# A change to a kernel

A Trainium2 kernel in raw Bass. Each change is traced through the code before it is run; then its result is given, and at the end why.

## The inputs

The reference program's inputs, by name, type and shape:

~~~text
L0_attn_tokens: float32 [4, 1024, 256]
L0_attn_qkv_w: float32 [768, 256]
L0_attn_qkv_b: float32 [768]
L0_attn_out_w: float32 [256, 256]
L0_attn_out_b: float32 [256]
L0_ffn_gate_w: float32 [256, 8]
L0_ffn_w1: float32 [8, 256, 1024]
L0_ffn_w2: float32 [8, 1024, 256]
L0_ffn_w3: float32 [8, 256, 1024]
L0_c: float32 [4, 256]
L0_wmod: float32 [256, 1536]
~~~

## The kernel

This version passes the check below. Parts that the changes do not touch are left out, as marked.

~~~python
from contextlib import ExitStack
import concourse.bass as bass
from concourse import mybir
F32 = mybir.dt.float32
F16 = mybir.dt.float16
ALU = mybir.AluOpType
ACT = mybir.ActivationFunctionType
AX = mybir.AxisListType
P = 128
B, S, D = 4, 1024, 256
H, HD = 16, 16
KD = D // P
TPB = S // P
NT = B * TPB
PAIRS = H // 2
HV = 2 * HD + 1
# ... lines 17 to 22 left out
CREDIT = 1
NORM_CAP = 1e12
SCALE = HD ** -0.5
E, F = 8, 1024
FC = F // P
ROWS = 256
RC = ROWS // P
BLOCKS = (2 * B * S + E * (ROWS - 1)) // ROWS
JITTER = 0.01
# ... lines 32 to 37 stand in the diff
    mod_dram = nc.dram_tensor("mod_dram", (B, 6 * D), F32, kind="Internal").ap()
    x1_dram = nc.dram_tensor("x1_dram", (B * S, D), F32, kind="Internal").ap()
    h2_dram = nc.dram_tensor("h2_dram", (B * S, D), F32, kind="Internal").ap()
    xs_dram = nc.dram_tensor("xs_dram", (BLOCKS * ROWS, D), F32, kind="Internal").ap()
# ... lines 42 to 50 stand in the diff
        def sem(name):
            return ctx.enter_context(nc.semaphore(name))
        modB = sb("modB", [P, B, 2, D])
        idn = sb("idn", [P, P])
# ... lines 55 to 57 left out
        wo = sb("wo", [P, KD, D])
        wog = sb("wog", [P, B, KD, D])
        ob = sb("ob", [P, D])
        gob = sb("gob", [P, B, D])
        rp = sb("rp", [P, TPB, 2, HD])
        ct = sb("ct", [P, KD, B])
        ce = sb("ce", [P, KD, B])
        cs = sb("cs", [P, KD, B])
        modT = sb("modT", [P, 2, KD, B])
        xA = sb("xA", [P, 2, D])
        xC = sb("xC", [P, 2, D])
        mod = sb("mod", [B, 6 * D])
        sgn = sb("sgn", [B, 2, D])
        eps = sb("eps", [P, 1])
        mhalf = sb("mhalf", [P, 2 * H])
# ... lines 73 to 79 left out
        qk = sb("qk", [P, 2 * H, HD])
        rc = sb("rc", [P, 2 * H, HD])
        rs_ = sb("rs_", [P, 2 * H, HD])
        ss = sb("ss", [P, 2 * H])
        inv = sb("inv", [P, 2 * H])
# ... lines 85 to 87 left out
        EX = sb("EX", [P, 4, S])
        PH = sb("PH", [P, 4, S], F16)
        PL = sb("PL", [P, 4, S], F16)
        wm = EX[:, 0:3, :].rearrange("p a n -> p (a n)").rearrange("p (k n) -> p k n", k=KD)
        gaB = EX[:, 3, :].rearrange("p (b d) -> p b d", b=B)
        QT = sb("QT", [P, 2, S], F16)
        KT = sb("KT", [P, 2, S], F16)
        orec = sb("orec", [P, 2, TPB])
        osum = sb("osum", [P, 2, TPB, HD])
        AT = sb("AT", [P, 2, TPB, D])
        aS = sb("aS", [P, D])
        aT = sb("aT", [P, KD, P])
        xg = sb("xg", [P, D])
# ... lines 101 to 113 stand in the diff
        s_xA = [sem(f"s_xA{u}") for u in range(2)]
        s_xC = [sem(f"s_xC{u}") for u in range(2)]
# ... lines 116 to 132 stand in the diff
        a_qk_ps = sem("a_qk_ps")
        a_v_ps = sem("a_v_ps")
        a_qk = sem("a_qk")
        a_vps = sem("a_vps")
        a_v = sem("a_v")
        a_rope = sem("a_rope")
        a_ss = sem("a_ss")
        a_inv = sem("a_inv")
        a_split = sem("a_split")
# ... lines 142 to 153 left out
        c_at_ps = sem("c_at_ps")
        c_at = sem("c_at")
        c_proj = sem("c_proj")
        c_xg = sem("c_xg")
        c_x1 = sem("c_x1")
        c_step = sem("c_step")
        c_var = sem("c_var")
        c_pool = sem("c_pool")
        c_rstd = sem("c_rstd")
        c_xn = sem("c_xn")
        c_h2 = sem("c_h2")
        c_st = [sem(f"c_st{u}") for u in range(2)]
        c_h2T_ps = sem("c_h2T_ps")
        c_h2T = sem("c_h2T")
        c_lg_ps = sem("c_lg_ps")
        c_lg = sem("c_lg")
        x_v = x.rearrange("b (t p) d -> p (b t) d", p=P)
# ... lines 171 to 189 stand in the diff
                            body(stages, u, it * 2 + (r0 + u), it * 2 + (t0 + u), it * 2 + (b0 + u), it * 2 + (c0 + u))
        def wait_split(eng, j, b, before):
            if j in LO_POOL:
# ... lines 193 to 206 stand in the diff
            sp.dma_start(ob[:], out_b.rearrange("(a n) -> a n", a=1).to_broadcast([P, D])).then_inc(s_w, 16)
            sp.dma_start(idn[:], ident).then_inc(s_w, 16)
            sp.dma_start(idn16[:], ident16).then_inc(s_w, 16)
            sp.dma_start(rp[:], rope).then_inc(s_w, 16)
            sp.dma_start(gw[:], gate_w.rearrange("(k p) e -> p k e", p=P)).then_inc(s_w, 16)
            sp.wait_ge(mod_ready, 6)
            sp.dma_start(mod_dram, mod[:]).then_inc(s_modb, 16)
            sp.wait_ge(s_modb, 16)
# ... lines 215 to 221 stand in the diff
                if "C" in stages:
                    sp.wait_ge(c_xg, c + 1)
                    sp.dma_start(xC[:, u:u + 1, :], x_v[:, bass.ds((c + 2) % NT, 1), :]).then_inc(s_xC[u], 16)
# ... lines 225 to 238 stand in the diff
            nc.scalar.activation(ce[:], ct[:], ACT.Exp, scale=-1.0).then_inc(silu_exp, 1)
            def turned(u, t, i):
                act.wait_ge(t_ps, t * 4 + (i + 1))
                half = slice(i // 2 * 512, (i // 2 + 1) * 512)
                nc.scalar.copy((QT, KT)[i % 2][:, u, half], psM[i % 2][:]).then_inc((t_q, t_k)[i % 2], 1)
            def body(stages, u, r, t, b, c):
# ... lines 245 to 250 stand in the diff
                        act.wait_ge(b_scores, b * STEPS + (j + 1))
                        wait_split(act, (j - 4) % STEPS, b, int(j < 4))
                        exp = nc.scalar.activation(EX[:, j % 4, :], psS[j % 2][:], ACT.Exp, scale=SCALE)
# ... lines 254 to 257 left out
                    if j == 0 and "C" in stages:
                        act.wait_ge(c_at_ps, c + CREDIT)
                        act.wait_ge(b_o, (c // TPB + 1) * (2 * PAIRS) + 2)
# ... lines 261 to 266 stand in the diff
                            ins = nc.scalar.activation(hTA[:, k, :], psM[0][:, k * P:(k + 1) * P], ACT.Identity,
                                                       bias=modT[:, 0, k, bat], scale=modT[:, 1, k, bat])
                        ins.then_inc(a_hT, 1)
                    if j == 3 and "C" in stages:
                        act.wait_ge(c_at_ps, c + 1 + CREDIT)
                        nc.scalar.copy(aT[:].rearrange("p k t -> p (k t)"), psM[1][:, 0:D]).then_inc(c_at, 1)
# ... lines 273 to 286 stand in the diff
        @block.gpsimd
        def _(pool):
# ... lines 289 to 303 stand in the diff
                    pool.wait_ge(c_x1, c + CREDIT)
                    nc.gpsimd.tensor_tensor(xg[:], xC[:, u, :],
# ... lines 306 to 312 stand in the diff
                    pool.wait_ge(a_qk, r + 1 + CREDIT)
                    pool.wait_ge(a_split, r * 2 + 2)
                    nc.gpsimd.tensor_tensor(rc[:], qk[:], cos, ALU.mult)
                    nc.gpsimd.tensor_tensor(rs_[:, :, 0::2], qk[:, :, 1::2], sine[:, :, 0::2], ALU.mult)
# ... lines 317 to 319 left out
                if "L" in stages:
                    pool.wait_ge(a_step, (r + 2) * 4 + 4)
                    nc.gpsimd.tensor_tensor(veA[:], mvA[:, 1:2], eps[:], ALU.add).then_inc(a_pool, 1)
                    pool.wait_ge(a_pool, r + 3)
                    nc.gpsimd.tensor_tensor(rsA[:], veA[:], mhalf[:, 0:1], ALU.pow).then_inc(a_rstd, 1)
# ... lines 325 to 345 stand in the diff
            phases(pool, body)
        @block.vector
        def _(dve):
            dve.wait_ge(silu_exp, 1)
            nc.vector.tensor_scalar(ce[:], ce[:], 1.0, None, ALU.add).then_inc(silu_done, 1)
            dve.wait_ge(silu_done, 1)
            nc.vector.reciprocal(ce[:], ce[:]).then_inc(silu_done, 1)
# ... lines 353 to 384 stand in the diff
                nc.vector.tensor_tensor(t[:, 2:3], st[:, 1:2], st[:, 4:5], ALU.subtract).then_inc(step, 1)
                dve.wait_ge(step, i * per + 2)
                nc.vector.tensor_scalar(mv[:, 0:1], t[:, 0:1], 0.5, None, ALU.mult)
                nc.vector.scalar_tensor_tensor(out=t[:, 2:3], in0=t[:, 2:3], scalar=0.25, in1=t[:, 2:3],
                                               op0=ALU.mult, op1=ALU.mult).then_inc(step, 1)
                dve.wait_ge(step, i * per + 3)
                nc.vector.scalar_tensor_tensor(out=mv[:, 1:2], in0=t[:, 1:2], scalar=1.0 / D, in1=t[:, 2:3],
# ... lines 392 to 399 stand in the diff
                        nc.vector.tensor_copy(vt[:, :, 0:HD], vA[:]).then_inc(a_v, 1)
                        dve.wait_ge(a_v, r * 2 + 1)
                        nc.vector.tensor_tensor(vt[:, :, HD:2 * HD], vA[:], vt[:, :, 0:HD], ALU.subtract).then_inc(a_v, 1)
# ... lines 403 to 416 left out
                    if j == 5 and "C" in stages:
                        dve.wait_ge(c_proj, c + 1)
                        dve.wait_ge(c_xg, c + 1)
                        dve.wait_ge(c_st[u], 32 * (c // 2) + 32)
# ... lines 421 to 427 stand in the diff
                    if j == 7 and "A" in stages:
                        dve.wait_ge(a_qk_ps, r + 2)
                        if "R" in stages:
# ... lines 431 to 441 stand in the diff
                        dve.wait_ge(a_norm, r + 1)
                        for part in range(2):
                            for q in range(2):
                                dst = QK[:, bass.ds((r // TPB) % 2, 1), bass.ds(r % TPB, 1), q, :, :, :].rearrange(
# ... lines 446 to 478 left out
        def _(pe):
# ... lines 480 to 483 left out
            for free in (a_hT, a_vps, a_qk, c_at, c_x1, c_at_ps, c_h2T, c_lg):
                pe.sem_inc(free, CREDIT)
            pe.sem_inc(b_o, 2)
# ... lines 487 to 504 stand in the diff
                        continue
                    i = order.index(me)
                    for back in range(1, len(order) + 1):
                        prev = order[(i - back) % len(order)]
                        new = 0 if back > i else 1
# ... lines 510 to 517 stand in the diff
                            return
            def scores(u, j):
                kt, hh = j // 2, j % 2
                rows = slice(64 * hh, 64 * hh + 64)
                for q in range(QCH):
                    mm = nc.tensor.matmul(psS[j % 2][:, q * 512:(q + 1) * 512], KT[rows, u, kt * P:(kt + 1) * P],
# ... lines 524 to 549 left out
            def body(stages, u, r, t, b, c):
                if stages == "first":
                    pe.wait_ge(a_vps, TPB + 1 + CREDIT)
                    pe.wait_ge(a_qk, TPB + 1 + CREDIT)
                    for i in range(4):
                        if i >= 2:
                            pe.wait_ge((t_q, t_k)[i % 2], 1)
# ... lines 557 to 564 stand in the diff
                        pe.wait_ge(a_xn, r + 2)
                        free_bank("hT", stages, r, t, c)
                        for k in range(KD):
                            mm = nc.tensor.transpose(psM[0][:, k * P:(k + 1) * P], xnA[:, k * P:(k + 1) * P], idn[:])
                        mm.then_inc(a_hT_ps, 1)
                    if j == 2 and "B" in stages:
                        pe.wait_ge(t_k, b * 2 + 2)
                    if j == 2 and "C" in stages:
                        pe.wait_ge(c_copy, c + 1)
                        free_bank("at", stages, r, t, c)
                        for k in range(KD):
                            mm = nc.tensor.transpose(psM[1][:, k * P:(k + 1) * P], aS[:, k * P:(k + 1) * P], idn[:])
                        mm.then_inc(c_at_ps, 1)
                    if j == 3 and "A" in stages:
                        pe.wait_ge(a_hT, r + 2 + CREDIT)
                        for k in range(KD):
                            mm = nc.tensor.matmul(psM[0][:, 0:D], hTA[:, k, :], wqkv[:, k, 2 * D:3 * D],
# ... lines 582 to 590 left out
                    if j == 6 and "A" in stages:
                        free_bank("qk", stages, r, t, c)
                        for k in range(KD):
# ... lines 594 to 608 stand in the diff
                    if "T" in stages and j in T_AT:
                        turn(stages, r, t, c, T_AT.index(j))
                    if "B" not in stages:
# ... lines 612 to 625 left out
def experts(nc, w1, w2, w3, ident, below, counts, mod_dram, x1_dram, h2_dram, xs_dram, ys_dram, LG, out):
    with ExitStack() as ctx:
        def sb(name, shape, dt=F32):
            return ctx.enter_context(nc.sbuf_tensor(name, shape, dt))
        def sem(name):
            return ctx.enter_context(nc.semaphore(name))
        NE = [P, NT, E]
# ... lines 633 to 639 stand in the diff
        key = sb("key", NE)
        hot = sb("hot", [P, 2, NT, E])
        both = sb("both", NE)
# ... lines 643 to 650 left out
        mult = sb("mult", [P, 2, NT])
        posf = sb("posf", [P, 2, NT])
        pos = sb("pos", [P, 2, NT], mybir.dt.uint32)
        ge = sb("ge", [P, E, 16])
        nblk = sb("nblk", [P, E])
        first = sb("first", [P, 4, E])
# ... lines 657 to 659 left out
        wf = sb("wf", [P, 2, 3, KD * F])
# ... lines 661 to 666 left out
        hf = sb("hf", [P, 2, GU, ROWS])
# ... lines 668 to 675 stand in the diff
        psY = [ctx.enter_context(nc.psum_tensor(f"psY{i}", [P, RC, D], F32)) for i in range(2)]
# ... lines 677 to 684 stand in the diff
# ... lines 685 to 689 left out
        s_w = [sem(f"s_w{u}") for u in range(2)]
# ... lines 691 to 701 left out
# ... lines 702 to 710 stand in the diff
        chunks = (KD, KD, FC)
        W2 = 2
        ys_v = ys_dram.rearrange("(g p) d -> p g d", p=P)
        xs_v = xs_dram.rearrange("(g p) d -> p g d", p=P)
# ... lines 715 to 722 left out
        def _(sp):
            sp.dma_start(bel[:], below).then_inc(s_in, 16)
            sp.dma_start(cnt[:], counts).then_inc(s_in, 16)
            sp.dma_start(eye[:], ident).then_inc(s_in, 16)
# ... lines 727 to 734 stand in the diff
                sp.wait_ge(w_lo, i * 3 + 3)
                for n in range(3):
                    c = chunks[n]
                    sp.dma_start(wf[:, u, n, :].rearrange("p (c f) -> p c f", c=c), w_v[n][:, bass.ds(e * c, c), :]).then_inc(s_w[u], 16)
                sp.wait_ge(r_sent, 2 * NT * 16)
                sp.wait_ge(m_xT_ps, i + 1)
                sp.dma_start(xr[:, u, :, :], xs_v[:, bass.ds(i * RC, RC), :]).then_inc(s_xr[u], 16)
            blocks(sp, body)
# ... lines 743 to 751 stand in the diff
# ... lines 752 to 763 left out
            def body(u, i, more):
                for p in range(STEPS_E):
                    act.wait_ge(m_gu, i * STEPS_E + (p + 1))
                    act.wait_ge(m_hf, i * STEPS_E + (p + 1))
                    nc.scalar.activation(sg[:, p % 2, :, :], psG[p % 2][:, :, 0, :], ACT.Silu, scale=1.0 / WS).then_inc(m_sg, 1)
                    if more and p < 3:
                        split_w(1 - u, i + 1, p)
                if more:
                    split_x(1 - u, i + 1)
                act.wait_ge(m_y_ps, i + 3)
                act.wait_ge(s_ys[u], 16 * (i // 2) + 16)
                nc.scalar.activation(yr[:, u, :, :], psY[u][:], ACT.Copy, scale=1.0 / WS).then_inc(m_y, 1)
                act.wait_ge(m_y, i + 3)
                act.dma_start(ys_v[:, bass.ds(i * RC, RC), :], yr[:, u, :, :]).then_inc(s_ys[u], 16)
            blocks(act, body)
            act.wait_ge(s_ys[0], 16 * (BLOCKS // 2 + 2))
            act.wait_ge(s_ys[1], 16 * (BLOCKS // 2 + 1))
# ... lines 781 to 787 stand in the diff
                    nc.gpsimd.indirect_dma_start(xs_dram, bass.IndirectOffsetOnAxis(ap=pos[:, n, t:t + 1], axis=0),
                                                 H2[:, t, :], None).then_inc(r_sent, 16)
            def body(u, i, more):
                for p in range(STEPS_E):
                    pool.wait_ge(m_hh, i * STEPS_E + (p + 1))
                    nc.gpsimd.tensor_tensor(hl[:, u, p * GU:(p + 1) * GU, :], hf[:, p % 2, :, :],
                                            hh[:, u, p * GU:(p + 1) * GU, :], ALU.subtract).then_inc(m_hl, 1)
            blocks(pool, body)
# ... lines 796 to 806 stand in the diff
            def link(ins):
                steps[0] += 1
                ins.then_inc(r_step, 1)
# ... lines 810 to 816 stand in the diff
                src = (LG, lg2)[n]
# ... lines 818 to 885 left out
            def body(u, i, more):
                for p in range(STEPS_E):
                    dve.wait_ge(m_sg, i * STEPS_E + (p + 1))
                    dve.wait_ge(m_hl, i * STEPS_E + (p + 1))
                    nc.vector.scalar_tensor_tensor(out=hf[:, p % 2, :, :], in0=psG[p % 2][:, :, 1, :], scalar=1.0 / WS,
                                                   in1=sg[:, p % 2, :, :], op0=ALU.mult, op1=ALU.mult).then_inc(m_hf, 1)
                    if p == 0:
                        dve.wait_ge(m_y_ps, i + 1)
                    dve.wait_ge(m_hf, i * STEPS_E + (p + 3))
                    nc.vector.tensor_copy(hh[:, u, p * GU:(p + 1) * GU, :], hf[:, p % 2, :, :]).then_inc(m_hh, 1)
                    if more and p > 0:
                        split_w(1 - u, i + 1, p - 1)
                if more:
                    split_x(1 - u, i + 1)
# ... lines 900 to 917 stand in the diff
# ... lines 918 to 935 left out
            def body(u, i, more):
                pe.wait_ge(m_xT, i + 1)
                pe.wait_ge(w_lo, i * 3 + (2 + 6))
                for p in range(STEPS_E):
                    pe.wait_ge(m_hf, i * STEPS_E + (p + 1))
                    for g in range(GU):
                        f = p * GU + g
                        for n in range(2):
                            for k in range(KD):
                                for a, b in HALVES:
                                    mm = nc.tensor.matmul(psG[p % 2][:, g, n, :], (wh, wl)[a][:, u, n, k * F + f * P:k * F + (f + 1) * P],
                                                          (xh, xl)[b][:, u, k, :], start=(k == 0 and (a, b) == (0, 0)),
                                                          stop=(k == KD - 1 and (a, b) == HALVES[-1]), skip_group_check=True)
                    mm.then_inc(m_gu, 1)
                if more:
                    turn(1 - u, i + 1)
                pe.wait_ge(m_y, i + 1)
                pe.wait_ge(w_lo, i * 3 + (3 + 6))
                for f in range(FC):
                    if f % GU == 0:
                        pe.wait_ge(m_hl, i * STEPS_E + (f // GU + 1 + 2))
                    for r in range(RC):
                        for a, b in HALVES:
                            mm = nc.tensor.matmul(psY[u][:, r, :], (hh, hl)[a][:, u, f, r * P:(r + 1) * P],
                                                  (wh, wl)[b][:, u, W2, f * D:(f + 1) * D],
                                                  start=(f == 0 and r == 0 and (a, b) == (0, 0)), stop=(f == FC - 1), skip_group_check=True)
                mm.then_inc(m_y_ps, 1)
# ... lines 963 to 967 left out
    pos = np.arange(S, dtype=np.float32)
    freq = (np.float32(1.0) / np.float32(2500) ** (np.arange(HD // 2, dtype=np.float32) / np.float32(HD // 2))).astype(np.float32)
    theta = pos[:, None] * freq[None, :]
    rope = np.stack([np.repeat(np.cos(theta), 2, axis=1),
                     np.stack([-np.sin(theta), np.sin(theta)], axis=2).reshape(S, HD)], axis=1)
    rope = np.ascontiguousarray(rope.reshape(TPB, P, 2, HD).transpose(1, 0, 2, 3)).astype(np.float32)
# ... lines 974 to 1001 left out
~~~

## The check

Each version is built for the chip and then run in the instruction-level simulator with its race detector on. The run must end, and the outputs must be finite and agree with the reference within bounds. A version can fail by a data race, a semaphore race, a deadlock, NaN or inf, wrong values, a read of memory that it has not written, or a refusal by the build. The simulator fills memory that was never written with NaN and refuses most reads of bytes that still belong to an earlier tile. The race detector takes semaphore waits and drains, with what follows from them, as order. Queue order serves between TensorE's matmuls and transposes, except in the row-tile case below; on another engine it does not order a compute instruction's write after an earlier compute instruction's read, whatever the distance. It also counts as data races, when nothing orders them, two engines on one PSUM bank and 32-partition quadrant, reads included; two matmuls from different row tiles of one tiling mode into one bank and quadrant; and two Pool instructions in which different Q7 cores both read or both write the same 16 partitions, the cores being counted from each operand's start partition. A wait on an engine's compute instruction covers its earlier compute instructions. Most reads of SBUF or PSUM bytes last written under another tensor's name are refused, padding included.

## Change 1, to the kernel above

~~~diff
--- before.py
+++ after.py
@@ -32,6 +32,7 @@
 LOWEST = -3.0e38
 GU = 2
 STEPS_E = FC // GU
+YA, YO = 8, 4
 WS = 64.0
 SA, CA, GA, SB, CB, GB = range(6)
 def adaln(nc, x, qkv_wT, qkv_b, out_wT, out_b, cT, wmod, gate_w, w1, w2, w3, ident, ident16, rope, below, counts, out):
@@ -42,9 +43,9 @@
     ys_dram = nc.dram_tensor("ys_dram", (BLOCKS * ROWS, D), F32, kind="Internal").ap()
     with ExitStack() as whole:
         LG = whole.enter_context(nc.sbuf_tensor("LG", [P, NT, E], F32))
-        attention(nc, x, qkv_wT, qkv_b, out_wT, out_b, cT, wmod, gate_w, ident, ident16, rope, mod_dram, x1_dram, h2_dram, LG)
+        attention(nc, x, qkv_wT, qkv_b, out_wT, out_b, cT, wmod, gate_w, ident, ident16, rope, mod_dram, x1_dram, h2_dram, xs_dram, LG)
         experts(nc, w1, w2, w3, ident, below, counts, mod_dram, x1_dram, h2_dram, xs_dram, ys_dram, LG, out)
-def attention(nc, x, qkv_wT, qkv_b, out_wT, out_b, cT, wmod, gate_w, ident, ident16, rope, mod_dram, x1_dram, h2_dram, LG):
+def attention(nc, x, qkv_wT, qkv_b, out_wT, out_b, cT, wmod, gate_w, ident, ident16, rope, mod_dram, x1_dram, h2_dram, xs_dram, LG):
     with ExitStack() as ctx:
         def sb(name, shape, dt=F32):
             return ctx.enter_context(nc.sbuf_tensor(name, shape, dt))
@@ -101,13 +102,14 @@
         x1 = sb("x1", [P, 2, D])
         bnC = sb("bnC", [P, 6])
         dfC = sb("dfC", [P, 3])
-        mvC = sb("mvC", [P, 2])
+        mvC = sb("mvC", [P, 2, 2])
         veC = sb("veC", [P, 1])
-        rsC = sb("rsC", [P, 1])
+        rsC = sb("rsC", [P, 2, 1])
         xnC = sb("xnC", [P, D])
         h2 = sb("h2", [P, 2, D])
         h2T = sb("h2T", [P, KD, P])
         gw = sb("gw", [P, KD, E])
+        zero = sb("zero", [P, D])
         psS = [ctx.enter_context(nc.psum_tensor(f"psS{i}", [P, S], F32)) for i in range(2)]
         psO = [ctx.enter_context(nc.psum_tensor(f"psO{i}", [P, TPB, 64], F32)) for i in range(2)]
         psM = [ctx.enter_context(nc.psum_tensor(f"psM{i}", [P, 512], F32)) for i in range(2)]
@@ -116,17 +118,20 @@
         s_w = sem("s_w")
         s_modw = sem("s_modw")
         s_modb = sem("s_modb")
+        s_zero = sem("s_zero")
         setup = sem("setup")
         silu_exp = sem("silu_exp")
         silu_done = sem("silu_done")
         mod_ps = sem("mod_ps")
         mod_ready = sem("mod_ready")
+        mod_t = sem("mod_t")
         a_step = sem("a_step")
         a_rstd = sem("a_rstd")
         a_pool = sem("a_pool")
         a_turn = sem("a_turn")
         a_norm = sem("a_norm")
         a_sq = sem("a_sq")
+        a_root = sem("a_root")
         a_xn = sem("a_xn")
         a_hT_ps = sem("a_hT_ps")
         a_hT = sem("a_hT")
@@ -171,19 +176,28 @@
         PHASES = [("LAR", 0, 0, 0, 0, TPB // 2),
                   ("t", 0, 0, 0, 0, 1),
                   ("LARTB", TPB, 1, 0, 0, PAIRS // 2),
-                  ("LARTBC", 2 * TPB, PAIRS + 1, PAIRS, 0, PAIRS),
-                  ("TBC", 0, 3 * PAIRS + 1, 3 * PAIRS, 2 * TPB, PAIRS // 2 - 1),
-                  ("tBC", 0, 4 * PAIRS - 1, 4 * PAIRS - 2, 3 * TPB - 2, 1),
-                  ("C", 0, 0, 0, 3 * TPB, TPB // 2)]
+                  ("LARTBCD", 2 * TPB, PAIRS + 1, PAIRS, 0, PAIRS),
+                  ("TBCD", 0, 3 * PAIRS + 1, 3 * PAIRS, 2 * TPB, PAIRS // 2 - 1),
+                  ("tBCD", 0, 4 * PAIRS - 1, 4 * PAIRS - 2, 3 * TPB - 2, 1),
+                  ("c", 0, 0, 0, 3 * TPB, 0)]
+        def ahead(stages, c, u):
+            return (c - 1, 1 - u) if "E" in stages else (c, u)
         def phases(eng, body):
             body("L", 0, -2, 0, 0, 0)
             body("LA", 1, -1, 0, 0, 0)
             for stages, r0, t0, b0, c0, n in PHASES:
                 if stages == "t":
                     body("first", 0, 0, 0, 0, 0)
+                elif stages == "c":
+                    body("C", 0, 0, 0, 0, c0)
+                    with eng.Fori(0, TPB // 2 - 1) as it:
+                        for u in (1, 0):
+                            body("CDE", u, 0, 0, 0, it * 2 + (c0 + 2 - u))
+                    body("CDE", 1, 0, 0, 0, NT - 1)
+                    body("DE", 0, 0, 0, 0, NT)
                 elif n == 1:
-                    body("TBC", 0, r0, t0, b0, c0)
-                    body("BC", 1, r0 + 1, t0 + 1, b0 + 1, c0 + 1)
+                    body("TBCD", 0, r0, t0, b0, c0)
+                    body("BCD", 1, r0 + 1, t0 + 1, b0 + 1, c0 + 1)
                 else:
                     with eng.Fori(0, n) as it:
                         for u in range(2):
@@ -193,14 +207,15 @@
                 eng.wait_ge(p_split, (b + (1 - before)) * len(LO_POOL) + (LO_POOL.index(j) + 1))
             else:
                 eng.wait_ge(b_split, (b + (1 - before)) * len(LO_DVE) + (LO_DVE.index(j) + 1))
+        def mod_bank(n):
+            return psO[n][0:B].rearrange("b t n -> b (t n)") if n < 2 else psS[1][0:B, 0:512]
         block = ctx.enter_context(nc.Block())
         @block.sync
         def _(sp):
             sp.dma_start(ct[:], cT.rearrange("(k p) b -> p k b", p=P)).then_inc(s_modw, 16)
-            sp.dma_start(wm[:], wmod.rearrange("(k p) n -> p k n", p=P)).then_inc(s_modw, 16)
             for u in range(2):
                 sp.dma_start(xA[:, u, :], x_v[:, u, :]).then_inc(s_xA[u], 16)
-                sp.dma_start(xC[:, u, :], x_v[:, u, :]).then_inc(s_xC[u], 16)
+            sp.dma_start(wm[:], wmod.rearrange("(k p) n -> p k n", p=P)).then_inc(s_modw, 16)
             sp.dma_start(wqkv[:], qkv_wT.rearrange("(k p) n -> p k n", p=P)).then_inc(s_w, 16)
             sp.dma_start(wo[:], out_wT.rearrange("(k p) n -> p k n", p=P)).then_inc(s_w, 16)
             sp.dma_start(qkvb[:], qkv_b.rearrange("(a n) -> a n", a=1).to_broadcast([P, 3 * D])).then_inc(s_w, 16)
@@ -215,7 +230,13 @@
             m6 = mod_dram.rearrange("(a b) (s d) -> a b s d", a=1, s=6)
             sp.dma_start(gaB, m6[:, :, GA, :].to_broadcast([P, B, D])).then_inc(s_modb, 16)
             sp.dma_start(modB[:], m6[:, :, SB:CB + 1, :].to_broadcast([P, B, 2, D])).then_inc(s_modb, 16)
+            for u in range(2):
+                sp.dma_start(xC[:, u, :], x_v[:, u, :]).then_inc(s_xC[u], 16)
             def body(stages, u, r, t, b, c):
+                if stages == "first":
+                    sp.wait_ge(setup, 4)
+                    sp.dma_start(xs_dram.rearrange("(g p) d -> p g d", p=P),
+                                 zero[:].rearrange("p (a d) -> p a d", a=1).to_broadcast([P, BLOCKS * RC, D])).then_inc(s_zero, 16)
                 if "L" in stages:
                     sp.wait_ge(a_xn, r + 3)
                     sp.dma_start(xA[:, u:u + 1, :], x_v[:, bass.ds((r + 4) % NT, 1), :]).then_inc(s_xA[u], 16)
@@ -225,14 +246,17 @@
                     sp.wait_ge(c_x1, c + 1 + CREDIT)
                     sp.dma_start(x1_dram.rearrange("(g p) d -> p g d", p=P)[:, bass.ds(c, 1), :],
                                  x1[:, u:u + 1, :]).then_inc(c_st[u], 16)
-                    sp.wait_ge(c_h2, c * 2 + 2)
-                    sp.dma_start(h2_dram.rearrange("(g p) d -> p g d", p=P)[:, bass.ds(c, 1), :],
-                                 h2[:, u:u + 1, :]).then_inc(c_st[u], 16)
+                if "D" in stages:
+                    d, v = ahead(stages, c, u)
+                    sp.wait_ge(c_h2, d * 2 + 2)
+                    sp.dma_start(h2_dram.rearrange("(g p) d -> p g d", p=P)[:, bass.ds(d, 1), :],
+                                 h2[:, v:v + 1, :]).then_inc(c_st[v], 16)
             phases(sp, body)
             for u in range(2):
                 sp.wait_ge(c_st[u], 32 * NT // 2 + 32)
                 sp.wait_ge(s_xA[u], 16 * (NT // 2 + 2))
                 sp.wait_ge(s_xC[u], 16 * (NT // 2 + 1))
+            sp.wait_ge(s_zero, 16)
         @block.scalar
         def _(act):
             act.wait_ge(s_modw, 32)
@@ -245,6 +269,7 @@
                 if stages == "first":
                     for i in range(4):
                         turned(0, 0, i)
+                    act.wait_ge(setup, 6)
                     return
                 for j in range(STEPS):
                     if "B" in stages:
@@ -261,6 +286,8 @@
                         nc.scalar.copy(aS[:], AT[:, bass.ds((c // TPB) % 2, 1), bass.ds(c % TPB, 1), :]
                                        .rearrange("p a t d -> p (a t d)")).then_inc(c_copy, 1)
                     if j == 2 and "A" in stages:
+                        if stages == "LA":
+                            act.wait_ge(mod_t, 1)
                         act.wait_ge(a_hT_ps, r + 2)
                         bat = bass.ds((r + 1) // TPB % B, 1)
                         for k in range(KD):
@@ -273,14 +300,18 @@
                     if j == 4 and "R" in stages:
                         act.wait_ge(a_rope, r + 1)
                         nc.scalar.activation(rs_[:], rc[:], ACT.Square).then_inc(a_sq, 1)
-                    if j == 12 and "C" in stages:
-                        act.wait_ge(c_h2T_ps, c + 1)
+                    if j == 8 and "R" in stages and "B" not in stages:
+                        act.wait_ge(a_ss, r + 1)
+                        nc.scalar.sqrt(ss[:], ss[:]).then_inc(a_root, 1)
+                    if j == 12 and "D" in stages:
+                        act.wait_ge(c_h2T_ps, ahead(stages, c, u)[0] + 1)
                         nc.scalar.copy(h2T[:].rearrange("p k t -> p (k t)"), psM[1][:, 0:D]).then_inc(c_h2T, 1)
                     if "T" in stages and j - 1 in T_AT:
                         turned((u + 1) % 2, t, T_AT.index(j - 1))
-                if "C" in stages:
-                    act.wait_ge(c_lg_ps, c + 1)
-                    nc.scalar.copy(LG[:, bass.ds(c, 1), :].rearrange("p a e -> p (a e)"), psM[0][:, 0:E]).then_inc(c_lg, 1)
+                if "D" in stages:
+                    d = ahead(stages, c, u)[0]
+                    act.wait_ge(c_lg_ps, d + 1)
+                    nc.scalar.copy(LG[:, bass.ds(d, 1), :].rearrange("p a e -> p (a e)"), psM[0][:, 0:E]).then_inc(c_lg, 1)
                 if "T" in stages:
                     turned((u + 1) % 2, t, 3)
             phases(act, body)
@@ -289,15 +320,32 @@
             nc.gpsimd.memset(mhalf[:], -0.5).then_inc(setup, 1)
             nc.gpsimd.memset(eps[:], LN_EPS).then_inc(setup, 1)
             nc.gpsimd.memset(V[:, :, :, :, 2 * HD:HV], 1.0).then_inc(setup, 1)
-            pool.wait_ge(setup, 3)
-            pool.wait_ge(s_w, 16 * 8)
-            pool.wait_ge(s_modb, 48)
+            nc.gpsimd.memset(zero[:], 0.0).then_inc(setup, 1)
+            pool.wait_ge(setup, 4)
             def low(b, i):
                 j = LO_POOL[i]
                 pool.wait_ge(b_exp, b * STEPS + (j + 1))
                 pool.wait_ge(b_pv, b * STEPS + (j + 1))
                 nc.gpsimd.tensor_tensor(PL[:, j % 4, :], EX[:, j % 4, :], PH[:, j % 4, :], ALU.subtract).then_inc(p_split, 1)
+            def rms(u, c):
+                pool.wait_ge(c_step, c * 4 + 4)
+                nc.gpsimd.tensor_tensor(veC[:], mvC[:, u, 1:2], eps[:], ALU.add).then_inc(c_pool, 1)
+                pool.wait_ge(c_pool, c + 1)
+                nc.gpsimd.tensor_tensor(rsC[:, u, :], veC[:], mhalf[:, 0:1], ALU.pow).then_inc(c_rstd, 1)
+            def scaled(v, d):
+                bat = bass.ds(d // TPB, 1)
+                pool.wait_ge(c_xn, d + 1)
+                pool.wait_ge(c_st[v], 32 * (d // 2) + 32)
+                nc.gpsimd.tensor_tensor(h2[:, v, :], xnC[:], modB[:, bat, 1, :].rearrange("p a d -> p (a d)"),
+                                        ALU.mult).then_inc(c_h2, 1)
+                pool.wait_ge(c_h2, d * 2 + 1)
+                nc.gpsimd.tensor_tensor(h2[:, v, :], h2[:, v, :], modB[:, bat, 0, :].rearrange("p a d -> p (a d)"),
+                                        ALU.add).then_inc(c_h2, 1)
             def body(stages, u, r, t, b, c):
+                if stages == "first":
+                    pool.wait_ge(setup, 6)
+                    pool.wait_ge(s_modb, 48)
+                    return
                 if "C" in stages:
                     cbat = c // TPB
                     pool.wait_ge(s_xC[u], 16 * (c // 2) + 16)
@@ -306,7 +354,9 @@
                                             gob[:, bass.ds(cbat, 1), :].rearrange("p a d -> p (a d)"), ALU.add).then_inc(c_xg, 1)
                 if "B" in stages:
                     low(b, 0)
-                if "R" in stages:
+                if "E" in stages:
+                    scaled(*ahead(stages, c, u)[::-1])
+                if "R" in stages and "B" in stages:
                     tile = r % TPB
                     cos = rp[:, bass.ds(tile, 1), 0, :].to_broadcast([P, 2 * H, HD])
                     sine = rp[:, bass.ds(tile, 1), 1, :].to_broadcast([P, 2 * H, HD])
@@ -325,21 +375,12 @@
                 if "B" in stages:
                     low(b, 1)
                 if "C" in stages:
-                    pool.wait_ge(c_step, c * 4 + 4)
-                    nc.gpsimd.tensor_tensor(veC[:], mvC[:, 1:2], eps[:], ALU.add).then_inc(c_pool, 1)
-                    pool.wait_ge(c_pool, c + 1)
-                    nc.gpsimd.tensor_tensor(rsC[:], veC[:], mhalf[:, 0:1], ALU.pow).then_inc(c_rstd, 1)
-                if "R" in stages:
+                    rms(u, c)
+                if "R" in stages and "B" in stages:
                     pool.wait_ge(a_ss, r + 1)
                     nc.gpsimd.tensor_tensor(inv[:], ss[:], mhalf[:], ALU.pow).then_inc(a_inv, 1)
-                if "C" in stages:
-                    pool.wait_ge(c_xn, c + 1)
-                    pool.wait_ge(c_st[u], 32 * (c // 2) + 32)
-                    nc.gpsimd.tensor_tensor(h2[:, u, :], xnC[:], modB[:, bass.ds(cbat, 1), 1, :].rearrange("p a d -> p (a d)"),
-                                            ALU.mult).then_inc(c_h2, 1)
-                    pool.wait_ge(c_h2, c * 2 + 1)
-                    nc.gpsimd.tensor_tensor(h2[:, u, :], h2[:, u, :], modB[:, bass.ds(cbat, 1), 0, :].rearrange("p a d -> p (a d)"),
-                                            ALU.add).then_inc(c_h2, 1)
+                if "D" in stages and "E" not in stages:
+                    scaled(u, c)
                 if "B" in stages:
                     for i in range(2, len(LO_POOL)):
                         low(b, i)
@@ -353,32 +394,33 @@
             dve.wait_ge(silu_done, 2)
             nc.vector.tensor_tensor(cs[:], ct[:], ce[:], ALU.mult).then_inc(silu_done, 1)
             dve.wait_ge(mod_ps, 1)
-            for n in range(3):
-                ins = nc.vector.tensor_copy(mod[:, n * 512:(n + 1) * 512], (psM[0], psM[1], psS[1])[n][0:B, 0:512])
             nc.vector.tensor_copy(modT[:, 0, :, :], psS[0][:, 0:KD * B].rearrange("p (k b) -> p k b", k=KD))
             nc.vector.tensor_scalar(modT[:, 1, :, :], psS[0][:, KD * B:2 * KD * B].rearrange("p (k b) -> p k b", k=KD),
-                                    1.0, None, ALU.add).then_inc(mod_ready, 1)
-            dve.wait_ge(mod_ready, 1)
-            m6 = mod[:].rearrange("b (s d) -> b s d", s=6)
-            nc.vector.tensor_scalar(sgn[:], m6[:, GA::3, :], 0.0, 2.0, ALU.is_ge, ALU.mult).then_inc(mod_ready, 1)
-            nc.vector.tensor_scalar(m6[:, CA::3, :], m6[:, CA::3, :], 1.0, None, ALU.add)
-            dve.wait_ge(mod_ready, 2)
-            nc.vector.tensor_scalar(sgn[:], sgn[:], -1.0, None, ALU.add).then_inc(mod_ready, 1)
-            dve.wait_ge(mod_ready, 3)
-            nc.vector.tensor_tensor(m6[:, GA::3, :], m6[:, GA::3, :], sgn[:], ALU.mult).then_inc(mod_ready, 1)
-            dve.wait_ge(mod_ready, 4)
-            nc.vector.tensor_scalar(m6[:, GA::3, :], m6[:, GA::3, :], 0.25, None, ALU.max).then_inc(mod_ready, 1)
-            dve.wait_ge(mod_ready, 5)
-            nc.vector.tensor_tensor(m6[:, GA::3, :], m6[:, GA::3, :], sgn[:], ALU.mult).then_inc(mod_ready, 1)
-            dve.wait_ge(s_modb, 48)
-            dve.wait_ge(s_w, 16 * 8)
-            dve.wait_ge(setup, 3)
-            for b in range(B):
-                for k in range(KD):
-                    nc.vector.tensor_tensor(wog[:, b, k, :], wo[:, k, :], gaB[:, b, :], ALU.mult)
-                ins = nc.vector.tensor_tensor(gob[:, b, :], ob[:], gaB[:, b, :], ALU.mult)
-            ins.then_inc(setup, 2)
-            dve.wait_ge(setup, 5)
+                                    1.0, None, ALU.add).then_inc(mod_t, 1)
+            def mod_rows():
+                dve.wait_ge(mod_ps, 2)
+                for n in range(3):
+                    ins = nc.vector.tensor_copy(mod[:, n * 512:(n + 1) * 512], mod_bank(n))
+                ins.then_inc(mod_ready, 1)
+                dve.wait_ge(mod_ready, 1)
+                m6 = mod[:].rearrange("b (s d) -> b s d", s=6)
+                nc.vector.tensor_scalar(sgn[:], m6[:, GA::3, :], 0.0, 2.0, ALU.is_ge, ALU.mult).then_inc(mod_ready, 1)
+                nc.vector.tensor_scalar(m6[:, CA::3, :], m6[:, CA::3, :], 1.0, None, ALU.add)
+                dve.wait_ge(mod_ready, 2)
+                nc.vector.tensor_scalar(sgn[:], sgn[:], -1.0, None, ALU.add).then_inc(mod_ready, 1)
+                dve.wait_ge(mod_ready, 3)
+                nc.vector.tensor_tensor(m6[:, GA::3, :], m6[:, GA::3, :], sgn[:], ALU.mult).then_inc(mod_ready, 1)
+                dve.wait_ge(mod_ready, 4)
+                nc.vector.tensor_scalar(m6[:, GA::3, :], m6[:, GA::3, :], 0.25, None, ALU.max).then_inc(mod_ready, 1)
+                dve.wait_ge(mod_ready, 5)
+                nc.vector.tensor_tensor(m6[:, GA::3, :], m6[:, GA::3, :], sgn[:], ALU.mult).then_inc(mod_ready, 1)
+            def gates():
+                dve.wait_ge(s_modb, 48)
+                for b in range(B):
+                    for k in range(KD):
+                        nc.vector.tensor_tensor(wog[:, b, k, :], wo[:, k, :], gaB[:, b, :], ALU.mult)
+                    ins = nc.vector.tensor_tensor(gob[:, b, :], ob[:], gaB[:, b, :], ALU.mult)
+                ins.then_inc(setup, 2)
             def variance(step, i, per, st, mv, t):
                 dve.wait_ge(step, i * per + 1)
                 nc.vector.tensor_tensor(t[:, 0:2], st[:, 1:3], st[:, 4:6], ALU.add)
@@ -392,8 +434,24 @@
                                                op0=ALU.mult, op1=ALU.add).then_inc(step, 1)
             def body(stages, u, r, t, b, c):
                 if stages == "first":
+                    gates()
                     return
+                if stages == "LA":
+                    mod_rows()
+                    dve.wait_ge(s_w, 16 * 8)
+                    dve.wait_ge(setup, 4)
                 for j in range(STEPS):
+                    if j == 1 and "R" in stages and "B" not in stages:
+                        tile = r % TPB
+                        cos = rp[:, bass.ds(tile, 1), 0, :].to_broadcast([P, 2 * H, HD])
+                        sine = rp[:, bass.ds(tile, 1), 1, :].to_broadcast([P, 2 * H, HD])
+                        dve.wait_ge(a_qk, r + 1 + CREDIT)
+                        dve.wait_ge(a_split, r * 2 + 2)
+                        nc.vector.tensor_tensor(rc[:], qk[:], cos, ALU.mult)
+                        nc.vector.tensor_tensor(rs_[:, :, 0::2], qk[:, :, 1::2], sine[:, :, 0::2], ALU.mult)
+                        nc.vector.tensor_tensor(rs_[:, :, 1::2], qk[:, :, 0::2], sine[:, :, 1::2], ALU.mult).then_inc(a_turn, 1)
+                        dve.wait_ge(a_turn, r + 1)
+                        nc.vector.tensor_tensor(rc[:], rc[:], rs_[:], ALU.add).then_inc(a_rope, 1)
                     if j == 1 and "R" in stages:
                         vt = V[:, bass.ds((r // TPB) % 2, 1), bass.ds(r % TPB, 1), :, :].rearrange("p a t h d -> p (a t h) d")
                         dve.wait_ge(a_vps, r + 1 + CREDIT)
@@ -421,7 +479,7 @@
                         nc.vector.tensor_tensor(x1[:, u, :], psM[1][:, 0:D], xg[:], ALU.add).then_inc(c_x1, 1)
                         dve.wait_ge(c_x1, c + 1 + CREDIT)
                         nc.vector.bn_stats(bnC[:], x1[:, u, :]).then_inc(c_step, 1)
-                        variance(c_step, c, 4, bnC, mvC, dfC)
+                        variance(c_step, c, 4, bnC, mvC[:, u, :], dfC)
                     if j == 6 and "R" in stages:
                         dve.wait_ge(a_sq, r + 1)
                         nc.vector.tensor_reduce(ss[:], rs_[:], AX.X, ALU.add).then_inc(a_ss, 1)
@@ -431,11 +489,15 @@
                             dve.wait_ge(a_rope, r + 1)
                         nc.vector.tensor_tensor(qk[:].rearrange("p h d -> p (h d)"), psM[1][:], qkvb[:, 0:2 * D],
                                                 ALU.add).then_inc(a_qk, 1)
-                    if j == 8 and "C" in stages:
-                        dve.wait_ge(c_rstd, c + 1)
-                        nc.vector.tensor_scalar(xnC[:], x1[:, u, :], mvC[:, 0:1], rsC[:, 0:1],
+                    if j == (0 if "E" in stages else 8) and "D" in stages:
+                        d, v = ahead(stages, c, u)
+                        dve.wait_ge(c_rstd, d + 1)
+                        nc.vector.tensor_scalar(xnC[:], x1[:, v, :], mvC[:, v, 0:1], rsC[:, v, :],
                                                 ALU.subtract, ALU.mult).then_inc(c_xn, 1)
                     if j == 11 and "R" in stages:
+                        if "B" not in stages:
+                            dve.wait_ge(a_root, r + 1)
+                            nc.vector.reciprocal(inv[:], ss[:]).then_inc(a_inv, 1)
                         dve.wait_ge(a_inv, r + 1)
                         nc.vector.scalar_tensor_tensor(out=rc[:], in0=inv[:].rearrange("p (h a) -> p h a", a=1).to_broadcast([P, 2 * H, HD]),
                                                        scalar=NORM_CAP, in1=rc[:], op0=ALU.min, op1=ALU.mult).then_inc(a_norm, 1)
@@ -487,18 +549,17 @@
             for u in range(2):
                 pe.sem_inc(c_st[u], 32)
             pe.wait_ge(silu_done, 3)
-            for n in range(3):
-                for k in range(KD):
-                    mm = nc.tensor.matmul((psM[0], psM[1], psS[1])[n][0:B, 0:512], cs[:, k, :], wm[:, k, n * 512:(n + 1) * 512],
-                                          start=(k == 0), stop=(k == KD - 1))
             for n in range(2 * KD):
                 for k in range(KD):
                     mm = nc.tensor.matmul(psS[0][:, n * B:(n + 1) * B], wm[:, k, n * P:(n + 1) * P], cs[:, k, :],
                                           start=(k == 0), stop=(k == KD - 1))
             mm.then_inc(mod_ps, 1)
-            pe.wait_ge(mod_ready, 1)
+            for n in range(3):
+                for k in range(KD):
+                    mm = nc.tensor.matmul(mod_bank(n), cs[:, k, :], wm[:, k, n * 512:(n + 1) * 512],
+                                          start=(k == 0), stop=(k == KD - 1))
+            mm.then_inc(mod_ps, 1)
             pe.wait_ge(s_w, 16 * 8)
-            pe.wait_ge(setup, 5)
             def free_bank(me, stages, r, t, c):
                 for order in (["hT", "v", "q0", "q1", "lg"], ["at", "proj", "qk", "k0", "h2T", "k1"]):
                     if me not in order:
@@ -510,8 +571,11 @@
                         if prev in ("hT", "v", "qk") and "A" in stages:
                             pe.wait_ge({"hT": a_hT, "v": a_vps, "qk": a_qk}[prev], r + (1 + new + CREDIT))
                             return
-                        if prev in ("at", "proj", "h2T", "lg") and "C" in stages:
-                            pe.wait_ge({"at": c_at, "proj": c_x1, "h2T": c_h2T, "lg": c_lg}[prev], c + (new + CREDIT))
+                        if prev in ("at", "proj") and "C" in stages:
+                            pe.wait_ge({"at": c_at, "proj": c_x1}[prev], c + (new + CREDIT))
+                            return
+                        if prev in ("h2T", "lg") and "D" in stages:
+                            pe.wait_ge({"h2T": c_h2T, "lg": c_lg}[prev], ahead(stages, c, 0)[0] + (new + CREDIT))
                             return
                         if prev[0] in "qk" and prev != "qk" and "T" in stages:
                             pe.wait_ge({"q": t_q, "k": t_k}[prev[0]], (t + (new - 1)) * 2 + (int(prev[1]) + 1))
@@ -557,8 +621,10 @@
                         turn("", r, 0, c, i)
                     pe.wait_ge(t_q, 2)
                     pe.wait_ge(t_k, 1)
+                    pe.wait_ge(mod_ready, 1)
                     scores(0, 0)
                     scores(0, 1)
+                    pe.wait_ge(setup, 6)
                     return
                 for j in range(STEPS):
                     if j == 1 and "A" in stages:
@@ -594,15 +660,16 @@
                             mm = nc.tensor.matmul(psM[1][:, :], hTA[:, k, :], wqkv[:, k, 0:2 * D],
                                                   start=(k == 0), stop=(k == KD - 1))
                         mm.then_inc(a_qk_ps, 1)
-                    if j == 11 and "C" in stages:
-                        pe.wait_ge(c_h2, c * 2 + 2)
+                    if j == 11 and "D" in stages:
+                        d, v = ahead(stages, c, u)
+                        pe.wait_ge(c_h2, d * 2 + 2)
                         free_bank("h2T", stages, r, t, c)
                         for k in range(KD):
-                            mm = nc.tensor.transpose(psM[1][:, k * P:(k + 1) * P], h2[:, u, k * P:(k + 1) * P], idn[:])
+                            mm = nc.tensor.transpose(psM[1][:, k * P:(k + 1) * P], h2[:, v, k * P:(k + 1) * P], idn[:])
                         mm.then_inc(c_h2T_ps, 1)
-                    if j == 14 and "C" in stages:
+                    if j == 14 and "D" in stages:
                         free_bank("lg", stages, r, t, c)
-                        pe.wait_ge(c_h2T, c + 1 + CREDIT)
+                        pe.wait_ge(c_h2T, ahead(stages, c, u)[0] + 1 + CREDIT)
                         for k in range(KD):
                             mm = nc.tensor.matmul(psM[0][:, 0:E], h2T[:, k, :], gw[:, k, :], start=(k == 0), stop=(k == KD - 1))
                         mm.then_inc(c_lg_ps, 1)
@@ -633,7 +700,6 @@
         H2 = sb("H2", [P, NT, D])
         X1 = H2
         gbB = sb("gbB", [P, B, D])
-        zero = sb("zero", [P, D])
         eye = sb("eye", [P, P])
         bel = sb("bel", [P, 2, P])
         cnt = sb("cnt", [P, 64])
@@ -668,8 +734,8 @@
         hh = sb("hh", [P, 2, FC, ROWS], F16)
         hl = sb("hl", [P, 2, FC, ROWS], F16)
         yr = sb("yr", [P, 2, RC, D])
-        ya = sb("ya", [P, 2, 2, D])
-        yo = sb("yo", [P, 2, D])
+        ya = wf[:].rearrange("p a n f -> p (a n f)").rearrange("p (y n d) -> p y n d", n=2, d=D)
+        yo = sb("yo", [P, YO, D])
         psR = ctx.enter_context(nc.psum_tensor("psR", [P, 2, NT, E], F32))
         psX = ctx.enter_context(nc.psum_tensor("psX", [P, KD, ROWS], F32))
         psG = [ctx.enter_context(nc.psum_tensor(f"psG{i}", [P, GU, 2, ROWS], F32)) for i in range(2)]
@@ -677,8 +743,6 @@
         s_in = sem("s_in")
         s_h2 = sem("s_h2")
         s_x1 = sem("s_x1")
-        s_zero = sem("s_zero")
-        z_ready = sem("z_ready")
         s_blk = sem("s_blk")
         r_step = sem("r_step")
         r_dif = sem("r_dif")
@@ -702,9 +766,9 @@
         m_y_ps = sem("m_y_ps")
         m_y = sem("m_y")
         s_ys = [sem(f"s_ys{u}") for u in range(2)]
-        f_y = [sem(f"f_y{u}") for u in range(2)]
+        f_y = [sem(f"f_y{u}") for u in range(YA)]
         f_step = sem("f_step")
-        s_out = [sem(f"s_out{u}") for u in range(2)]
+        s_out = [sem(f"s_out{u}") for u in range(YO)]
         rows = lambda d: d.rearrange("(g p) d -> p g d", p=P)
         w_v = (w1.rearrange("e (k p) f -> p (e k) f", p=P), w3.rearrange("e (k p) f -> p (e k) f", p=P),
                w2.rearrange("e (f p) d -> p (e f) d", p=P))
@@ -727,8 +791,6 @@
             m6 = mod_dram.rearrange("(a b) (s d) -> a b s d", a=1, s=6)
             sp.dma_start(gbB[:], m6[:, :, GB, :].to_broadcast([P, B, D])).then_inc(s_in, 16)
             sp.dma_start(H2[:], rows(h2_dram)).then_inc(s_h2, 16)
-            sp.wait_ge(z_ready, 1)
-            sp.dma_start(xs_v, zero[:].rearrange("p (a d) -> p a d", a=1).to_broadcast([P, BLOCKS * RC, D])).then_inc(s_zero, 16)
             sp.wait_ge(s_blk, 1)
             def body(u, i, more):
                 e = sp.value_load(blki[0:1, bass.ds(i, 1)], min_val=0, max_val=E - 1)
@@ -743,9 +805,9 @@
             sp.dma_start(X1[:], rows(x1_dram)).then_inc(s_x1, 16)
             for t in range(NT):
                 sp.wait_ge(f_step, 4 * t + 4)
-                sp.dma_start(rows(out.rearrange("b s d -> (b s) d"))[:, t, :], yo[:, t % 2, :]).then_inc(s_out[t % 2], 16)
-            for u in range(2):
-                sp.wait_ge(s_out[u], 16 * NT // 2)
+                sp.dma_start(rows(out.rearrange("b s d -> (b s) d"))[:, t, :], yo[:, t % YO, :]).then_inc(s_out[t % YO], 16)
+            for u in range(YO):
+                sp.wait_ge(s_out[u], 16 * NT // YO)
         @block.scalar
         def _(act):
             act.wait_ge(r_dif, 1)
@@ -781,7 +843,6 @@
         @block.gpsimd
         def _(pool):
             pool.wait_ge(s_h2, 16)
-            pool.wait_ge(s_zero, 16)
             pool.wait_ge(r_pos, 1)
             for t in range(NT):
                 for n in range(2):
@@ -796,11 +857,11 @@
             pool.wait_ge(s_ys[0], 16 * (BLOCKS // 2 + 2))
             pool.wait_ge(s_ys[1], 16 * (BLOCKS // 2 + 1))
             for t in range(NT):
-                if t >= 2:
-                    pool.wait_ge(f_step, 4 * (t - 1) - 1)
+                if t >= YA:
+                    pool.wait_ge(f_step, 4 * (t - YA) + 2)
                 for n in range(2):
-                    nc.gpsimd.indirect_dma_start(ya[:, t % 2, n, :], None, ys_dram,
-                                                 bass.IndirectOffsetOnAxis(ap=pos[:, n, t:t + 1], axis=0)).then_inc(f_y[t % 2], 16)
+                    nc.gpsimd.indirect_dma_start(ya[:, t % YA, n, :], None, ys_dram,
+                                                 bass.IndirectOffsetOnAxis(ap=pos[:, n, t:t + 1], axis=0)).then_inc(f_y[t % YA], 16)
         @block.vector
         def _(dve):
             steps = [0]
@@ -810,7 +871,6 @@
                 dve.wait_ge(r_step, steps[0])
             def over(a, n=NT):
                 return a.rearrange("p (t a) -> p t a", a=1).to_broadcast([P, n, E])
-            nc.vector.memset(zero[:], 0.0).then_inc(z_ready, 1)
             dve.wait_ge(s_in, 64)
             order = cnt[:, 0:E].rearrange("p (a e) -> p a e", a=1).to_broadcast(NE)
             for n in range(2):
@@ -900,18 +960,18 @@
             blocks(dve, body)
             dve.wait_ge(s_x1, 16)
             for t in range(NT):
-                y = ya[:, t % 2, :, :]
-                dve.wait_ge(f_y[t % 2], 32 * (t // 2 + 1))
-                if t >= 2:
-                    dve.wait_ge(s_out[t % 2], 16 * (t // 2))
-                nc.vector.tensor_scalar(yo[:, t % 2, :], y[:, 0, :], mult[:, 0, t:t + 1], None, ALU.mult).then_inc(f_step, 1)
+                y = ya[:, t % YA, :, :]
+                dve.wait_ge(f_y[t % YA], 32 * (t // YA + 1))
+                if t >= YO:
+                    dve.wait_ge(s_out[t % YO], 16 * (t // YO))
+                nc.vector.tensor_scalar(yo[:, t % YO, :], y[:, 0, :], mult[:, 0, t:t + 1], None, ALU.mult).then_inc(f_step, 1)
                 dve.wait_ge(f_step, 4 * t + 1)
-                nc.vector.scalar_tensor_tensor(out=yo[:, t % 2, :], in0=y[:, 1, :], scalar=mult[:, 1, t:t + 1], in1=yo[:, t % 2, :],
+                nc.vector.scalar_tensor_tensor(out=yo[:, t % YO, :], in0=y[:, 1, :], scalar=mult[:, 1, t:t + 1], in1=yo[:, t % YO, :],
                                                op0=ALU.mult, op1=ALU.add).then_inc(f_step, 1)
                 dve.wait_ge(f_step, 4 * t + 2)
-                nc.vector.tensor_tensor(yo[:, t % 2, :], yo[:, t % 2, :], gbB[:, t // TPB, :], ALU.mult).then_inc(f_step, 1)
+                nc.vector.tensor_tensor(yo[:, t % YO, :], yo[:, t % YO, :], gbB[:, t // TPB, :], ALU.mult).then_inc(f_step, 1)
                 dve.wait_ge(f_step, 4 * t + 3)
-                nc.vector.tensor_tensor(yo[:, t % 2, :], yo[:, t % 2, :], X1[:, t, :], ALU.add).then_inc(f_step, 1)
+                nc.vector.tensor_tensor(yo[:, t % YO, :], yo[:, t % YO, :], X1[:, t, :], ALU.add).then_inc(f_step, 1)
         @block.tensor
         def _(pe):
             for free in (m_y_ps, m_hf, m_hl, m_y, m_xT_ps):
~~~

### Trace

1. Hunks in order.
- YA=8, YO=4 added; `xs_dram` passed to attention.
- `mvC`, `rsC` get a parity slot; `zero` moves to attention; new `s_zero`, `mod_t`, `a_root`.
- PHASES: C splits into C and D, with a tail "C", "CDE", "DE" using `ahead`.
- `mod_bank`: psO[0], psO[1] replace psM; psS[1] stays.
- SP: `wm` and `xC` loads move, zero DMA in "first", h2 store under D.
- Act: waits `setup` 6 and `mod_t`, new sqrt of `ss`.
- Pool: zero memset, `rms`, `scaled`, R only with B.
- DVE: `mod_rows`, `gates`, rope and reciprocal when B is absent, D at j 0 or 8.
- PE: mod matmul order, `free_bank` for D, h2T and lg under D.
- Experts: `ya` lies in `wf`, rings of 8 and 4, zeroing removed.

2. Start-up deadlock? SP issues eight `s_w` loads, then waits `mod_ready` 6. DVE reaches `mod_rows()` after body "L", which needs only xA[0], issued earlier, and Pool's rstd, whose wait is `setup` 4 (four memsets). PE raises `mod_ps` to 2 waiting only on `silu_done`. DVE's `s_w` 128 is already issued. In "LA", Act waits `mod_t`, raised before the bodies. The start moves.

3. PSUM in start-up. psS takes 4 banks, psO 2, psM 2. `psO[n][0:B]` flattens to [4, 512], one bank. DVE reads it after `mod_ps` 2, and the third copy raises `mod_ready` to 1. PE waits `mod_ready` 1 before `scores(0, 0)` and `scores(0, 1)`; this covers the earlier modT reads of psS[0] too. psM is free for the transposes without a wait.

4. EX overlay: can an exp overwrite `wm` or `gaB`? Act waits `setup` 6 before its first B body. The 6 comes from `gates()`, after `s_modb` 48, after `mod_ready` 6, after `mod_ps` 2. Both overlays have been read. `setup` 4 cannot be met by the +2, because DVE itself waits for 4 in "LA" first.

5. Removed waits. Pool lost `s_w` 128 and reads `rp` only in R with B, after `setup` 6; DVE waited `s_w` before raising it. PE lost `setup` 5 but waits 6 before the bodies that use `wog`. `modB` and `gob` follow from Pool's `s_modb` 48 and `setup` 6.

6. Rope on DVE, r=0..7. rc is rewritten at j 1 after `a_split` r*2+2, the count Pool used; the credit line is left out, but Pool would have needed the same credit at r=0. `a_turn` r+1 covers the products before the add. qk at j 7 is written after `a_rope` r+1, covering its DVE readers. The earlier reduce of rs_ is closed by `a_root`, which Act raises after `a_ss`. Act's in-place sqrt lies between `a_ss` and `a_root`. The next ss write follows `a_inv`, covering the reciprocal's read; the next inv write follows `a_norm`. 1/sqrt(ss) equals ss^-0.5.

7. Handover of `a_turn`, `a_rope`, `a_inv` from DVE to Pool at r=8: could two engines' increments meet one wait? Pool starts r=8 only after `setup` 6, which DVE raises after its r=7 waits. Act's `a_rope` 8 wait precedes `a_root` 8, which DVE waited for. Ordered.

8. Pool's L work without R: veA is rewritten after `a_step` of the new tile, and DVE's new stats follow its previous `a_rstd` wait. That covers the earlier pow.

9. Tail indices. "C" is c=24, u=0. The loop gives 25 (u=1), 26 (u=0), up to 29, 30; then 31 (u=1), and "DE" with c=32, u=0 gives d=31, v=1. D covers 24..31 once each. `c_st` ends at 32 + 16*32 = 544 = `32 * NT // 2 + 32`; s_xC at 17*16.

10. Tail waits, c=25. DVE j 0 waits `c_rstd` 25, raised in body 24. Pool's `scaled(1 - u, 24)` waits `c_xn` 25, then `rms(1, 25)` waits DVE's stats at j 5. PE j 11 waits `c_h2` 50. No cycle. DVE at c=26 waits `c_st[0]` 448, needing the h2 store of 24, which SP issues in body 25.

11. Tail buffers. Is xnC overwritten while Pool reads? `c_rstd` c follows `scaled(c-2)` in Pool's order, and a wait covers earlier instructions. At c=25, `rms(24)` follows `scaled(23)`. x1[u], mvC[u] are rewritten after `c_st[u]` shows the h2 store of c-2, hence xnC(c-2). veC's old pow is covered by `c_xn`. bnC and dfC are covered by the j 0 `c_rstd` wait. For h2[v], `c_xn` c implies `c_proj` of c-1, after PE's transpose of c-3.

12. psM[1] at c=24: "at" with D absent falls back to `c_x1` 25, not the evacuation of h2T 23. Does PE overwrite it? In body 23, PE at j 14 waited `c_h2T` 25 before lg, so the copy is done. At c=25 "at" waits `c_h2T` 24+1. "h2T" waits `c_x1` c+2, proj's evacuation. In "DE" it waits `c_h2T` 32; proj(31) was already waited for ahead of h2T(30). For lg, `c_lg` d+1 is tile d-1. LG gets all 32 tiles.

13. Zeroing xs_dram: SP waits `setup` 4, sends the same broadcast, and waits `s_zero` 16 before the attention block ends; the scatter is in the next block, as h2_dram's reads are.

14. `ya` in wf: wf holds 12288 floats per partition, so 24 slots of 512; 8 are used. Gathers follow both `s_ys` waits (39 blocks: 20 and 19, plus credits). The last output needs PE's `w_lo` waits, so the splits have read wf. The name stays wf.

15. Final rings. Pool at t=8 waits `f_step` 2, after y[:, 1] of tile 0 is read; t=31 waits 94, tile 23's second step. DVE waits `f_y` 32*(t//8+1), both gathers. yo at t=4 waits `s_out[0]` 16; the final wait is 16*32/4 = 128. Both rings are exact.

16. Space: attention grows by about 1 KiB, experts shrink by 2 KiB; hidden tensors prevent a total. New Pool operands are SBUF only, and the scalars are [P, 1].

17. No fault found. The riskiest access is the "at" transpose into psM[1] at c=24, closed by `pe.wait_ge(c_h2T, ahead(stages, c, u)[0] + 1 + CREDIT)` in body 23. The version is expected to pass; what remains is in the hidden lines.

Verdict before the run: it passes the check (chance of passing: 84 in 100).

### Result

The version failed with a data race.

~~~text
PsumBankConflict: PSUM bank conflict (core 0): DVE READ(psM1) and the earlier PE WRITE(psM1) both use PSUM bank 7, partitions 0-31, and nothing orders them: the earlier instruction is PE instruction #10138 and engine DVE is only synchronized with PE instructions through #10136.
Prior Instruction I-9480 :  PE Matmult out=[dt.float32@psM1_set+128:[[512, 128], [1, 128]]] in=[dt.float32@idn_set:[[128, 128], [1, 128]], dt.float32@aS_set+128:[[256, 128], [1, 128]]] start_tensor_calc=True stop_tensor_calc=True is_transpose=True tile_size=(128, 128) tile_position=(0, 0)  update:S[c_at_ps]++1
Current Instruction I-4484 : DVE TensorTensor wait:S[c_st0]>=416 out=[dt.float32@x1_set:[[512, 128], [1, 256]]] in=[dt.float32@psM1_set:[[512, 128], [1, 256]], dt.float32@xg_set:[[256, 128], [1, 256]]] op=AluOpType.add  update:S[c_x1]++1
~~~

## Trying a fix

DVE's `x1` add reads `psM[1]` while PE's second "at" transpose may be writing it. `c_st0` >= 416 means 32 * 12 + 32, so with u=0 the tile is c=24. DVE's `c_proj` wait covers PE only through #10136, so the transpose, #10138, belongs to body 25. There `free_bank("at")` stops at "h2T" and waits `c_h2T` for 24 + 0 + CREDIT = 25, which is tile 23's evacuation. Body 24 is the new "C" body without D, so the bank's last user is proj(24), released by `c_x1` 26. Step 12 took the 25 as enough. The repair needs `c_x1` c + CREDIT before "at" in E bodies. From c=26 on, h2T(c-2) follows proj(c-1), so the existing wait must stay. "proj", "h2T" and "lg" recount correctly, including "DE".

~~~diff
--- before.py
+++ after.py
@@ -638,4 +638,6 @@
                     if j == 2 and "C" in stages:
                         pe.wait_ge(c_copy, c + 1)
+                        if "E" in stages:
+                            pe.wait_ge(c_x1, c + CREDIT)
                         free_bank("at", stages, r, t, c)
                         for k in range(KD):
~~~

At c=25 PE now waits `c_x1` 26, so DVE's read of proj(24) ends before the transpose. No cycle arises: DVE's add in body 24 needs only `c_proj` 25, `c_xg` 25 and earlier stores. The next `c_x1` increment needs `c_proj` 26, which follows this wait. In later bodies the wait repeats the one before h2T. Space is unchanged. The remaining risk is a hidden fault in the tail or in the reuse of `wf`. Chance of passing: 82 in 100.

The patched version passed the check.

The run confirms that ordering PE's "at" transpose after `c_x1` at c=25 clears the fault; the patched version was not run on a chip. It cures it and gives up only PE's freedom to start that transpose during the add. From c=26 on the wait adds nothing. "so the existing wait must stay" is false: in body c-1, before "lg", PE already waited for `c_h2T` c, the same count. A special case in `free_bank` would also do. PE's "proj" matmuls and their bank wait stand in left-out lines, so their place between "at" and "h2T" is taken from the message, the order list and DVE's waits.

## Why change 1 failed

The deciding rule, from the check, is that two engines on one PSUM bank and quadrant need an order between them, reads included; queue order serves between TensorE's matmuls and transposes, except in the row-tile case.

Before the change the same position waited for `c_h2T` 26, tile 24's h2T. PE issued that transpose only after waiting for tile 24's add.

A chip would be harmed (not run): DVE could read transposed data in place of the projection. If both engines overlap, the Trainium skill's PSUM page gives `PSUM_COLLISION` with wrong read data.

The trace in hindsight. Step 12 went wrong. It says "At c=25 "at" waits `c_h2T` 24+1." and moves on, without asking which bank user came last.

Listing `psM[1]` at the seam would have shown it: proj(23), h2T(23), at(24), proj(24), at(25). `free_bank` judges by the current body's stages, while the previous body was "C".

At c=26 the wait is 26, h2T(24), which followed `c_x1` 27, tile 25, so only one place fails.

Step 17 chose the transpose at c=24, which is indeed closed, and missed its neighbour one body later, so its "No fault found." is false. Step 16 also miscounts, without bearing on the result: experts lose `zero` (1 KiB) and the old `ya` (4 KiB) and gain 2 KiB in `yo`, so they shrink by 3 KiB, not 2. The other step counts recounted here (39 blocks, 544, 448, tiles 25 to 30) hold.

To carry over. When a stage is delayed by one tile and a helper derives bank waits from the current body's stages, list the bank's users across the seam and check that the awaited count, or an order that already stands, covers the last real user, not only the usual one.
